# A change to a kernel

A Trainium2 kernel in raw Bass. Each change is traced through the code before it is run; then its result is given, and at the end why.

## The inputs

The reference program's inputs, by name, type and shape:

~~~text
L0_attn_hidden_states: float32 [4, 1024, 512]
L0_attn_Wq: float32 [512, 512]
L0_attn_Wk: float32 [512, 512]
L0_attn_Wv: float32 [512, 512]
L0_attn_Wo: float32 [512, 512]
L0_attn_bank_weights: float32 [16, 4]
L0_attn_memories: float32 [4, 16, 32, 32]
L0_attn_memory_norms: float32 [4, 16, 32]
L0_ffn_w_gate: float32 [512, 2048]
L0_ffn_w_up: float32 [512, 2048]
L0_ffn_w_down: float32 [2048, 512]
L0_c: float32 [4, 512]
L0_wmod: float32 [512, 3072]
~~~

## The kernel

This version passes the check below. Parts that the changes do not touch are left out, as marked.

~~~python
from contextlib import ExitStack
import concourse.bass as bass
from concourse import mybir
F32 = mybir.dt.float32
F32R = mybir.dt.float32r
BF16 = mybir.dt.bfloat16
U16 = mybir.dt.uint16
ALU = mybir.AluOpType
ACT = mybir.ActivationFunctionType
AX_X = mybir.AxisListType.X
P = 128
D = 512
T = 512
S = T // P
SLOTS = 2
K = D // P
B = 4
NB = 4
DH = 32
HG = P // DH
HALF = P // 2
PAIR = 2
J = 4
# ... lines 24 to 28 left out
QUAD = P // DH
SA, CA, GA, SB, CB, GB = range(6)
def adaln_kernel(nc, x, wqT, woT, bank_w, mem_hd, norm_hd, w_gate, w_up, w_down, cT, wmod, out):
    tokens = x.shape[0]
    NT = tokens // T
    TB = NT // B
    hidden = w_gate.shape[1]
    CHUNKS = hidden // CH
    PASSES = CHUNKS // SLOTS
    NT2 = NT * PASSES
    x1_dram = nc.dram_tensor("x1_scratch", (tokens, D), F32, kind="Internal").ap()
    acc_dram = nc.dram_tensor("acc_scratch", (tokens, D), F32, kind="Internal").ap()
    bits_dram = nc.dram_tensor("xn2_bits_scratch", (NT, T, 2 * D), U16, kind="Internal").ap()
    gate_dram = nc.dram_tensor("gates_scratch", (2, B, D), F32, kind="Internal").ap()
    def tiled(dram):
        return dram.rearrange("(t p s) d -> t p s d", p=P, s=S)
    x_t, x1_t, acc_t, out_t = tiled(x), tiled(x1_dram), tiled(acc_dram), tiled(out)
    with ExitStack() as ctx:
        def sem(name):
            return ctx.enter_context(nc.semaphore(name))
# ... lines 49 to 54 stand in the diff
            wq_hi = sba("wq_hi", [P, K, D], F32R)
            wq_lo = sba("wq_lo", [P, K, D], F32R)
            h1_hi = sba("h1_hi", [P, K, T], F32R)
            h1_lo = sba("h1_lo", [P, K, T], F32R)
            xn1 = sba("xn1", [P, S, D])
            h1_full = sba("h1_full", [P, K, T])
            exp_q = sba("exp_q", [P, 2, T])
            x_ring = sba("x_ring", [P, X_RING, S, D])
            sigma = sba("sigma", [P, K, T])
            sigma_hi = sba("sigma_hi", [P, K, T], F32R)
            sigma_lo = sba("sigma_lo", [P, K, T], F32R)
            mem_hi = sba("mem_hi", [P, K, NB * HALF], F32R)
            mem_lo = sba("mem_lo", [P, K, NB * HALF], F32R)
            banks_r0 = sba("banks_r0", [P, K, NB, P])
            with ExitStack() as setup_only:
                wmod_sb = setup_only.enter_context(nc.sbuf_tensor("wmod_sb", [P, 2, K, D], F32))
            banks_r = [banks_r0, sba("banks_r1", [P, K, NB, P])]
            wq_raw = banks_r0[:].rearrange("p a b c -> p a (b c)")
            combT_hi = [sba(f"combT_hi{i}", [P, K, P], F32R) for i in range(2)]
            combT_lo = [sba(f"combT_lo{i}", [P, K, P], F32R) for i in range(2)]
            combined = sba("combined", [P, K, P])
# ... lines 76 to 82 stand in the diff
            ident = sba("ident", [P, P])
            ones = sba("ones", [P, P])
            norm_raw = sba("norm_raw", [P, K, NB])
            norm_bd = sba("norm_bd", [P, K, DH])
            norm_rows = sba("norm_rows", [P, T])
            bank_sb = sba("bank_sb", [P, K * HG, NB])
            bank_red = sba("bank_red", [P, K * HG])
            active_sum = sba("active_sum", [P, NB])
            bank_gate = sba("bank_gate", [P, K, NB, HG])
            inv_norm = sba("inv_norm", [P, S, K, NB * HG])
            cT_sb = sba("cT_sb", [P, K, B])
            silu_c = sba("silu_c", [P, K, DH])
            gates = sba("gates", [P, 2, P])
            gate_sign = sba("gate_sign", [P, 2, P])
            mod_rows = gate_sign
            first_rows = gates
            ln_raw = sba("ln_raw", [P, 2, S, 6])
            ln_mv = sba("ln_mv", [P, 2, S, 2])
            ln_var = sba("ln_var", [P, 2, S])
            ln_sd = sba("ln_sd", [P, 2, S])
            ln_rstd = sba("ln_rstd", [P, 2, S])
            ln_shift = sba("ln_shift", [P, 2, S])
        def sbb(name, shape, dt=F32):
# ... lines 106 to 118 stand in the diff
        h_act = sbb("h_act", [P, SLOTS, J, T])
        h_abs = sbb("h_abs", [P, J, T])
        pair_hi = sbb("pair_hi", [P, 2, T])
        pair_lo = sbb("pair_lo", [P, 2, T])
        first_wins = sbb("first_wins", [P, 2, T], BF16)
        both_of = sbb("both_of", [P, 2, T], BF16)
        one_each = sbb("one_each", [P, 1, T], BF16)
        keep = sbb("keep", [P, J, T], BF16)
        hs_hi = sbb("hs_hi", [P, J, T], F32R)
        hs_lo = sbb("hs_lo", [P, J, T], F32R)
        y = over_x1[:, 0]
# ... lines 130 to 136 stand in the diff
        small_in, norm_in, wq_in, wo_in = map(sem, ("small_in", "norm_in", "wq_in", "wo_in"))
        wmod_in = [sem(f"wmod_in{i}") for i in range(6)]
        x_in = [sem(f"x_in{i}") for i in range(X_RING)]
        gates_out, ga_in, x1_out, bits_out = map(sem, ("gates_out", "ga_in", "x1_out", "bits_out"))
        ident_zero, ident_ready, consts_ready, setup_dve = map(sem, (
            "ident_zero", "ident_ready", "consts_ready", "setup_dve"))
        silu_c_ready, mods_mm, rows_mm, rows_done, gates_mm, active_mm, mods_ready, gates_ready = map(sem, (
            "silu_c_ready", "mods_mm", "rows_mm", "rows_done", "gates_mm", "active_mm", "mods_ready", "gates_ready"))
        gate_sign_done, gate_abs_done, norm_bd_ready = map(sem, ("gate_sign_done", "gate_abs_done", "norm_bd_ready"))
# ... lines 146 to 151 left out
        xn1_done, t1_done, h1_full_done, h1_hi_done, h1_lo_done = map(sem, (
            "xn1_done", "t1_done", "h1_full_done", "h1_hi_done", "h1_lo_done"))
        q_done, exp_done, neg_done, sigma_done, sigma_hi_done, sigma_lo_done = map(sem, (
            "q_done", "exp_done", "neg_done", "sigma_done", "sigma_hi_done", "sigma_lo_done"))
# ... lines 156 to 160 left out
        wo_done, attn_scaled_done, x1_done = map(sem, ("wo_done", "attn_scaled_done", "x1_done"))
        xn2_done, bits_done = map(sem, ("xn2_done", "bits_done"))
        w_in = [sem(f"w_in{i}") for i in range(3 * CHUNKS)]
        w_hi_done, w_lo_dve, w_lo_pool = map(sem, ("w_hi_done", "w_lo_dve", "w_lo_pool"))
        bits_in, bits_joined, h2_done, h2_hi_done, h2_lo_done = map(sem, (
            "bits_in", "bits_joined", "h2_done", "h2_hi_done", "h2_lo_done"))
# ... lines 167 to 171 left out
        block = ctx.enter_context(nc.Block())
        def w_dram(c, m):
            cols = slice(c * CH, (c + 1) * CH)
            if m == 2:
                return w_down[cols, :].rearrange("(p j) d -> p j d", j=J)
            return (w_gate, w_up)[m].rearrange("(k p) i -> p k i", p=P)[:, :, cols]
        def w_stage(c, m):
            return y if (c, m) == (1, 1) else w_raw[:].rearrange("p (a b) -> p a b", b=CH)
        def w_split_views(c, m):
# ... lines 181 to 187 stand in the diff
        RANK = {cm: i for i, cm in enumerate(SPLITS)}
        DVE_SPLITS = 4
        def w_lo_wait(eng, cm):
            if RANK[cm] < DVE_SPLITS:
                eng.wait_ge(w_lo_dve, RANK[cm] + 1)
            else:
                eng.wait_ge(w_lo_pool, RANK[cm] + 1 - DVE_SPLITS)
        LAST_ITEM = 2 * NT2 - 1
        LAST_HALVES = [slice(0, T // 2), slice(T // 2, T)]
# ... lines 197 to 199 left out
        def _(sp):
            with nc.allow_non_contiguous_dma(reason="16-byte rows of small tables"):
                sp.dma_start(cT_sb[:], cT.rearrange("(p k) b -> p k b", k=K)).then_inc(small_in, 16)
                wmod_k = wmod.rearrange("(p k) (i n) -> p i k n", k=K, n=D)
                def load_mod(block_, place_):
                    sp.dma_start(place_, wmod_k[:, block_]).then_inc(wmod_in[block_], 16)
                load_mod(SA, wmod_sb[:, 0])
                sp.dma_start(x_ring[:, place(0)], x_t[0]).then_inc(x_in[place(0)], 16)
                load_mod(CA, wmod_sb[:, 1])
# ... lines 209 to 215 stand in the diff
                sp.wait_ge(rows_mm, QUAD)
                load_mod(GB, wmod_sb[:, 0])
                sp.wait_ge(gate_ready, 1)
                load_mod(SB, xn2[:])
                sp.wait_ge(gates_mm, 2 * QUAD)
                sp.dma_start(x_ring[:, place(2)], x_t[2]).then_inc(x_in[place(2)], 16)
            sp.wait_ge(gates_ready, 1)
            for q in range(QUAD):
                sp.dma_start(gate_dram[:, :, q * P:(q + 1) * P].rearrange("g b d -> b g d"),
                             gates[DH * q:DH * q + B]).then_inc(gates_out, 16)
            sp.wait_ge(gates_out, 16 * QUAD)
            for b in range(B):
# ... lines 228 to 233 stand in the diff
            def store_bits(t):
                sp.wait_ge(bits_done, 4 * t + 4)
                sp.dma_start(bits_dram[t].rearrange("(s p) c -> p s c", p=P), xn2_bits).then_inc(bits_out, 16)
            def load_bits(t2, half, tile=None):
                tile = t2 if tile is None else tile
                sp.dma_start(bitsT.rearrange("p k h n -> p (k h) n"), bits_dram[tile][:, half * D:(half + 1) * D],
                             transpose=True).then_inc(bits_in, 16)
            def load_w(cm):
# ... lines 242 to 249 stand in the diff
                if t + 2 < NT:
                    sp.wait_ge(xn2_done, 4 * t)
# ... lines 252 to 276 stand in the diff
            def store_y(dst, tile, t2):
                sp.wait_ge(y_done, 4 * t2 + 4)
                sp.dma_start(dst[tile], y).then_inc(y_out, 16)
                sp.wait_ge(y_out, 16 * (t2 + 1))
# ... lines 281 to 286 stand in the diff
                sp.wait_ge(bits_joined, 4 * t + 6)
                load_bits(t + 1, 1)
                store_y(acc_t, t - 1, t - 1)
                load_y(x1_t, t)
                sp.wait_ge(bits_joined, 4 * t + 8)
                load_bits(t + 2, 0)
            t = NT - 2
            sp.wait_ge(bits_joined, 4 * t + 6)
            load_bits(t + 1, 1)
# ... lines 296 to 298 left out
            load_bits(NT, 0, tile=0)
            t = NT - 1
            sp.wait_ge(w_lo_pool, 2)
            load_w(SPLITS[6])
            sp.wait_ge(bits_joined, 4 * t + 6)
            load_bits(NT, 1, tile=0)
            sp.wait_ge(w_lo_pool, 3)
            load_w(SPLITS[7])
# ... lines 307 to 309 left out
            load_bits(NT + 1, 0, tile=1)
            for i in (8, 9, 10):
                sp.wait_ge(w_lo_pool, i - DVE_SPLITS)
                load_w(SPLITS[i])
            t = NT
            sp.wait_ge(bits_joined, 4 * t + 6)
            load_bits(t + 1, 1, tile=1)
            sp.wait_ge(w_lo_pool, 11 - DVE_SPLITS)
            load_w(SPLITS[11])
# ... lines 319 to 321 left out
            load_bits(t + 2, 0, tile=2)
            with sp.Fori(NT + 1, NT2 - 2) as t:
                sp.wait_ge(bits_joined, 4 * t + 6)
                load_bits(t + 1, 1, tile=t - NT + 1)
# ... lines 326 to 328 left out
                load_bits(t + 2, 0, tile=t - NT + 2)
            t = NT2 - 2
            sp.wait_ge(bits_joined, 4 * t + 6)
            load_bits(t + 1, 1, tile=t - NT + 1)
# ... lines 333 to 342 left out
        def _(pool):
# ... lines 344 to 347 left out
            def sigma_low(t, first=False):
                if not first:
                    pool.wait_ge(comb_done, 4 * t)
                for g in range(K):
                    pool.wait_ge(sigma_hi_done, 4 * t + g + 1)
                    nc.gpsimd.tensor_tensor(sigma_lo[:, g], sigma[:, g], sigma_hi[:, g].bitcast(F32),
                                            ALU.subtract).then_inc(sigma_lo_done, 1)
                pool.wait_ge(sigma_lo_done, 4 * t + 4)
            def h1_low(t, blocks):
                for k in blocks:
# ... lines 358 to 365 stand in the diff
            def tile(t, first=False, last=False):
                for s in range(S):
                    u = 4 * t + s
                    r = banks_r[s % 2][:].rearrange("p k n c -> p (k n c)").rearrange(
                        "p (b n c) -> p b n c", n=NB, c=HALF)
                    for i in range(2):
                        blocks = slice(i * K, (i + 1) * K)
                        pool.wait_ge(banks_r_done, 4 * u + 2 * i + 2)
                        nc.gpsimd.tensor_tensor(r[:, blocks, 0:2], r[:, blocks, 0:2], r[:, blocks, 2:4],
                                                ALU.add).then_inc(half_sum_done, 1)
                    pool.wait_ge(half_sum_done, 2 * u + 2)
                    if not (first and s == 0):
# ... lines 378 to 385 stand in the diff
                    sigma_low(t + 1)
            pool.wait_ge(wq_in, 16)
            for g in range(K):
                cols = slice(g * P, (g + 1) * P)
                nc.gpsimd.tensor_copy(wq_hi[:, :, cols], wq_raw[:, :, cols]).then_inc(wq_hi_ready, 1)
            sigma_low(0, first=True)
            pool.wait_ge(wo_hi_ready, 1)
            for g in range(K):
                ins = nc.gpsimd.tensor_tensor(wo_lo[:, g], set_up_stage[:, g], wo_hi[:, g].bitcast(F32), ALU.subtract)
# ... lines 395 to 399 left out
            def split_w(cm):
                hi, lo, raw = w_split_views(*cm)
                pool.wait_ge(w_hi_done, RANK[cm] + 1)
                for k in range(K):
                    ins = nc.gpsimd.tensor_tensor(lo[:, k], raw[:, k], hi[:, k].bitcast(F32), ALU.subtract)
                ins.then_inc(w_lo_pool, 1)
            def hs_low(n):
                for j in range(J):
                    pool.wait_ge(hs_hi_done, 4 * n + j + 1)
                    nc.gpsimd.tensor_tensor(hs_lo[:, j], h_abs[:, j], hs_hi[:, j].bitcast(F32),
                                            ALU.subtract).then_inc(hs_lo_done, 1)
            def hs_low_last(half):
                toks = LAST_HALVES[half]
                for j in range(J):
                    pool.wait_ge(hs_hi_done, 4 * (LAST_ITEM + half) + j + 1)
                    nc.gpsimd.tensor_tensor(h2_lo[:, j, toks], h_abs[:, j, toks], h2_hi[:, j, toks].bitcast(F32),
                                            ALU.subtract).then_inc(hs_lo_done, 1)
            def tile_b(t2, last=False):
                hs_low(2 * t2 - 1)
                hs_low(2 * t2)
                if not last:
                    h2_low(t2 + 1)
            split_w(SPLITS[4])
            hs_low(0)
            h2_low(1)
            split_w(SPLITS[5])
# ... lines 426 to 429 left out
            split_w(SPLITS[6])
            hs_low(2 * t2)
            split_w(SPLITS[7])
            h2_low(t2 + 1)
            t2 = NT
            hs_low(2 * t2 - 1)
            split_w(SPLITS[8])
            split_w(SPLITS[9])
            hs_low(2 * t2)
            split_w(SPLITS[10])
            h2_low(t2 + 1)
            split_w(SPLITS[11])
# ... lines 442 to 444 left out
            for half in range(2):
                hs_low_last(half)
        @block.scalar
        def _(act):
# ... lines 449 to 451 left out
            def normalize(t, which, dst, done):
                act.wait_ge(shift_done[which], t + 1)
                for s in range(S):
                    nc.scalar.activation(dst[:, s], x_ring[:, place(t), s], ACT.Identity,
                                         bias=ln_shift[:, which, s:s + 1],
                                         scale=ln_rstd[:, which, s:s + 1]).then_inc(done, 1)
# ... lines 458 to 460 left out
            def h1_split(t, first=False, before_last=lambda: None, part=None):
# ... lines 462 to 468 left out
                def hi(k):
                    act.wait_ge(h1_full_done, 4 * t + k + 1)
                    nc.scalar.activation(h1_hi[:, k], h1_full[:, k], ACT.Copy).then_inc(h1_hi_done, 1)
                if part != 1:
                    full(0)
                    if first:
                        hi(0)
# ... lines 476 to 478 left out
                    if not first:
                        act.wait_ge(q_done, 4 * t)
                        hi(0)
                    hi(1)
                if part != 0:
                    full(2)
                    hi(2)
                    full(3)
                    before_last()
                    hi(3)
            def split_bits(t, blocks):
                for s in blocks:
                    act.wait_ge(xn2_done, 4 * t + s + 1)
                    if s == 0:
                        act.wait_ge(bits_out, 16 * t)
                    words = xn2[:, s].bitcast(U16).rearrange("p (k d h) -> p k h d", k=K, h=2)
                    nc.scalar.activation(xn2_bits[:, s].rearrange("p (k h d) -> p k h d", k=K, h=2), words,
                                         ACT.Copy).then_inc(bits_done, 1)
            def sigma_exp(t, g, first=False):
                act.wait_ge(q_done, 4 * t + g + 1)
                if not (first and g < 2):
                    act.wait_ge(sigma_done, 4 * t + g - 1)
# ... lines 501 to 503 left out
            def sigma_high(t, g):
                act.wait_ge(sigma_done, 4 * t + g + 1)
# ... lines 506 to 527 left out
            normalize(0, 0, xn1, xn1_done)
# ... lines 529 to 532 left out
            def memories_high():
                act.wait_ge(mem_bd_ready, 1)
                nc.scalar.activation(mem_hi[:], xn2[:, :, 0:NB * HALF], ACT.Copy).then_inc(mem_hi_ready, 1)
# ... lines 536 to 545 left out
            def tile(t, first=False, last=False):
                for s in range(S):
# ... lines 548 to 551 left out
                    if s == 0:
                        norm_copy(t)
                        if not last:
                            ln_sqrt(t + 1, 0)
                            normalize(t + 1, 0, xn1, xn1_done)
                    if first and s in (1, 3):
                        copy_row(s // 2)
                    if s == 1:
                        if first or last:
                            transposed()
                        else:
                            h1_split(t + 1, before_last=transposed, part=0)
                        if not first:
                            ln_sqrt(t - 1, 1)
                    if s == 2:
                        if last:
# ... lines 568 to 589 stand in the diff
                if last:
                    h2_rest()
                else:
                    sigma_all(t + 1, between=h2_rest, before_high=lambda: combT_high(4 * t + 3, 1))
            def split_w(cm):
                hi, _, raw = w_split_views(*cm)
                act.wait_ge(w_in[RANK[cm]], 16)
                nc.scalar.activation(hi[:], raw, ACT.Copy).then_inc(w_hi_done, 1)
            def join_h2(t2, tile, k):
                is_first = isinstance(t2, int) and t2 == 0
                bits = bitsT_first[:, k] if is_first else bitsT[:, k % 2]
                if k == 0 and not is_first:
                    act.wait_ge(h2_lo_done, 4 * t2)
                act.wait_ge(bits_in, 32 * t2 + 16 * (k // 2) if not is_first else 16)
                nc.scalar.activation(h2_raw[:, k].bitcast(U16).rearrange("p (n h) -> p h n", h=2), bits,
                                     ACT.Copy).then_inc(bits_joined, 1)
                act.wait_ge(bits_joined, 4 * t2 + k + 1)
# ... lines 607 to 615 stand in the diff
            act.wait_ge(mods_ready, 2)
            with act.Fori(1, NT - 1) as t:
                tile(t)
            tile(NT - 1, last=True)
            combT_high(4 * NT - 1, 1)
            def hs_high(n, first=False):
                if not first:
                    act.wait_ge(down_done, 4 * n)
                for j in range(J):
                    act.wait_ge(kept_done, 4 * n + j + 1)
                    nc.scalar.activation(hs_hi[:, j], h_abs[:, j], ACT.Copy).then_inc(hs_hi_done, 1)
            def hs_high_last(half):
                if half == 0:
                    act.wait_ge(up_done, 8 * NT2)
                toks = LAST_HALVES[half]
                for j in range(J):
                    act.wait_ge(kept_done, 4 * (LAST_ITEM + half) + j + 1)
                    nc.scalar.activation(h2_hi[:, j, toks], h_abs[:, j, toks], ACT.Copy).then_inc(hs_hi_done, 1)
# ... lines 634 to 643 left out
            def item(n, cc, between={}, started=0):
                if started == 0:
                    silu(n, 0)
                for j in range(J):
                    if started <= j + 1 < J:
                        silu(n, j + 1)
                    absolute(n, cc, j)
                    if j in between:
                        between[j]()
            def tile_b(t2, tile=None, last=False):
                def join(k):
                    return lambda: join_h2(t2 + 1, tile, k)
                hs_high(2 * t2 - 1)
                item(2 * t2, 0, {} if last else {0: join(0), 1: join(1)})
                hs_high(2 * t2)
                item(2 * t2 + 1, 1, {} if last else {0: join(2), 1: join(3)})
                if not last:
                    act.wait_ge(up_done, 8 * t2 + 8)
                    h2_high(t2 + 1)
            last_tile = NT - 1
            silu(0, 0, first=True)
# ... lines 665 to 687 stand in the diff
            with act.Fori(1, NT - 1) as t2:
                tile_b(t2, t2 + 1)
            t2 = NT - 1
            hs_high(2 * t2 - 1)
            item(2 * t2, 0, {0: lambda: join_h2(NT, 0, 0), 1: lambda: join_h2(NT, 0, 1)})
            act.wait_ge(up_done, 8 * t2 + 4)
            split_w(SPLITS[6])
            hs_high(2 * t2)
            item(2 * t2 + 1, 1, {0: lambda: split_w(SPLITS[7]), 1: lambda: join_h2(NT, 0, 2),
                                 2: lambda: join_h2(NT, 0, 3)})
            act.wait_ge(up_done, 8 * t2 + 8)
            h2_high(t2 + 1)
            t2 = NT
            hs_high(2 * t2 - 1)
            item(2 * t2, 0, {0: lambda: split_w(SPLITS[8]), 1: lambda: join_h2(NT + 1, 1, 0),
                             2: lambda: split_w(SPLITS[9]), 3: lambda: join_h2(NT + 1, 1, 1)})
            hs_high(2 * t2)
            item(2 * t2 + 1, 1, {0: lambda: split_w(SPLITS[10]), 1: lambda: join_h2(NT + 1, 1, 2),
                                 2: lambda: join_h2(NT + 1, 1, 3)})
            act.wait_ge(up_done, 8 * t2 + 8)
            h2_high(t2 + 1)
            act.wait_ge(down_done, 4 * (2 * t2))
            split_w(SPLITS[11])
# ... lines 711 to 713 left out
            for half in range(2):
                hs_high_last(half)
        @block.vector
        def _(dve):
# ... lines 718 to 738 left out
            def h1_low(t, k):
                dve.wait_ge(h1_hi_done, 4 * t + k + 1)
                nc.vector.tensor_tensor(h1_lo[:, k], h1_full[:, k], h1_hi[:, k].bitcast(F32),
                                        ALU.subtract).then_inc(h1_lo_done, 1)
            def sigma_of(t, g):
                dve.wait_ge(exp_done, 4 * t + g + 1)
                nc.vector.scalar_tensor_tensor(out=sigma[:, g], in0=bank[g][:], scalar=0.0, in1=exp_q[:, g % 2],
                                               op0=ALU.max, op1=ALU.add).then_inc(sigma_done, 1)
            nc.vector.memset(silu_c[:], 0.0)
            nc.vector.memset(ones[:], 1.0).then_inc(consts_ready, 1)
            nc.vector.memset(xn2[:], 0.0)
# ... lines 750 to 760 left out
            def wq_low(g):
                cols = slice(g * P, (g + 1) * P)
                dve.wait_ge(wq_hi_ready, g + 1)
                nc.vector.tensor_tensor(wq_lo[:, :, cols], wq_raw[:, :, cols], wq_hi[:, :, cols].bitcast(F32),
                                        ALU.subtract).then_inc(wq_lo_ready, 1)
# ... lines 766 to 770 left out
            dve.wait_ge(norm_in, 48)
            link(nc.vector.tensor_reduce(bank_red[:], bank_sb[:], AX_X, ALU.max))
            nc.vector.tensor_tensor(bank_sb[:], bank_sb[:], bank_red[:].unsqueeze(2).broadcast_to([P, K * HG, NB]),
                                    ALU.subtract).then_inc(bank_shifted, 1)
# ... lines 775 to 777 left out
            mem_bd = xn2[:, :, 0:NB * HALF].rearrange("p k (n h e) -> p k n h e", n=NB, h=PAIR)
            norm_cols = norm_bd[:, :, 0:NB * HG].rearrange("p k (b n h) -> p k b n h", b=PAIR, n=NB)
            gate_cols = bank_gate[:].rearrange("p k n h -> p (k n h)").rearrange(
                "p (b n h) -> p b n h", n=NB, h=PAIR)
            for hh in range(HG):
                rows = slice(DH * hh, DH * hh + DH)
# ... lines 784 to 792 left out
            link(nc.vector.tensor_tensor(bank_sb[:], bank_sb[:],
                                         bank_red[:].unsqueeze(2).broadcast_to([P, K * HG, NB]), ALU.mult))
            dve.wait_ge(active_mm, 1)
            link(nc.vector.tensor_reduce(active_sum[:],
                                         bank[5][:, 0:K * NB].rearrange("p (k n) -> p n k", k=K), AX_X, ALU.add))
            link(nc.vector.tensor_scalar(active_sum[:], active_sum[:], NORM_EPS, None, ALU.is_ge))
            by_head = gate_cols.rearrange("p b n h -> p b h n")
            for h in range(PAIR):
                ins = nc.vector.tensor_tensor(by_head[:, :, h], bank_sb[:, h::PAIR],
                                              active_sum[:].unsqueeze(1).broadcast_to([P, PAIR * K, NB]), ALU.mult)
            link(ins)
            sigma_of(0, 0)
            for hh in range(HG):
                rows = slice(DH * hh, DH * hh + DH)
                pair, h = hh // PAIR, hh % PAIR
                gated = gate_cols[rows, pair::PAIR, :, h].unsqueeze(3).broadcast_to([DH, K, NB, DH])
                ins = nc.vector.tensor_tensor(mem_bd[rows, :, :, h, :], mem_raw[rows], gated, ALU.mult)
# ... lines 810 to 816 left out
            nc.vector.tensor_tensor(mem_lo[:], xn2[:, :, 0:NB * HALF], mem_hi[:].bitcast(F32),
                                    ALU.subtract).then_inc(gate_ready, 1)
            sigma_of(0, 3)
            for i in range(2):
                dve.wait_ge(gates_mm, QUAD * (i + 1))
                nc.vector.tensor_scalar(gate_sign[:, i], bank[4 + i][:, 0:P], 0.0, 0.5, ALU.is_ge,
                                        ALU.subtract).then_inc(gate_sign_done, 1)
# ... lines 824 to 832 left out
            def late_stats(tp, sp_, u):
                dve.wait_ge(x1_done, u + 1)
                ln_stats(tp, 1, sp_, bn2_done)
            def attn_rest(tp, sp_, u, between=lambda: None, stats=True):
# ... lines 837 to 844 left out
                nc.vector.tensor_tensor(xs, o[:], xs, ALU.add).then_inc(x1_done, 1)
                if stats:
                    late_stats(tp, sp_, u)
            def combT_low(u, par):
                dve.wait_ge(combT_hi_done, u + 1)
                nc.vector.tensor_tensor(combT_lo[par][:].rearrange("p k n -> p (k n)"), bank[4 + par][:],
                                        combT_hi[par][:].rearrange("p k n -> p (k n)").bitcast(F32),
                                        ALU.subtract).then_inc(combT_lo_done, 1)
            def split_w_low(cm):
                hi, lo, raw = w_split_views(*cm)
                dve.wait_ge(w_hi_done, RANK[cm] + 1)
                nc.vector.tensor_tensor(lo[:], raw, hi[:].bitcast(F32), ALU.subtract).then_inc(w_lo_dve, 1)
            def invert_norms(t, part):
# ... lines 858 to 862 left out
                found = bank[6][:].rearrange("p (s g c) -> p s g c", s=S, g=K)[:, subs, :, 0:NB * HG]
# ... lines 864 to 866 left out
            def scale_banks(u, s, first=False):
# ... lines 868 to 870 left out
                scaled = banks_r[s % 2][:].rearrange("p k n c -> p (k n c)").rearrange(
                    "p (g i b a e) -> p g i b a e", g=2, i=2, b=PAIR, e=DH)
                r = inv_norm[:, u % S].rearrange("p (g i) (b a) -> p g i b a", g=2, b=PAIR)
                for g in range(K):
                    dve.wait_ge(banks_done, 4 * u + g + 1)
                    nc.vector.tensor_tensor(
                        scaled[:, g // 2, :, g % 2],
                        bank[g][:].rearrange("p (i a e) -> p i a e", i=2, e=DH),
                        r[:, g // 2, :, g % 2].unsqueeze(3).broadcast_to([P, 2, NB * PAIR, DH]),
                        ALU.mult).then_inc(banks_r_done, 1)
            def tile(t, x_wait=None, first=False, last=False):
# ... lines 882 to 911 left out
                    next_scalars()
                    scale_banks(u, 0)
                invert_norms(t, 1)
                if first:
                    next_scalars()
                scale_banks(u + 1, 1, first)
                if first:
                    combT_low(u, 0)
# ... lines 920 to 927 stand in the diff
                scale_banks(u + 2, 0, first)
                if not first:
                    ln_scalars(t - 1, 1)
                if first:
# ... lines 932 to 943 stand in the diff
            def hidden_act(n, cc, j):
                dve.wait_ge(silu_done, 4 * n + j + 1)
                dve.wait_ge(up_done, 4 * n + j + 1)
                nc.vector.tensor_tensor(h_act[:, cc, j], bank[2 * (j % 2) + 1][:], silu_g[:, j % 2],
                                        ALU.mult).then_inc(h_done, 1)
            MASK_STEPS = 10
            def sparsify(n, cc, between=lambda: None, toks=slice(0, T), half=0):
                tl = toks.stop - toks.start
                def step(ins):
                    ins.then_inc(mask_step, 1)
                def done(i):
                    dve.wait_ge(mask_step, MASK_STEPS * (n + half) + i)
                even, odd = h_abs[:, 0:J:2, toks], h_abs[:, 1:J:2, toks]
# ... lines 957 to 971 left out
                step(nc.vector.tensor_tensor(kept[:, 0:J:2], both, firsts, ALU.add))
# ... lines 973 to 975 left out
                for j in range(J):
# ... lines 977 to 986 left out
            def tile_b(t2, last=False):
                for cc in range(SLOTS):
                    n = 2 * t2 + cc
                    for j in range(J):
# ... lines 991 to 993 left out
                    if last and cc == 1:
                        for half in range(2):
                            sparsify(n, cc, toks=LAST_HALVES[half], half=half)
                    else:
                        sparsify(n, cc)
            split_w_low(SPLITS[1])
# ... lines 1000 to 1008 left out
            split_w_low(SPLITS[2])
            hidden_act(0, 0, 2)
            split_w_low(SPLITS[3])
            hidden_act(0, 0, 3)
            sparsify(0, 0, between=lambda: hidden_act(1, 1, 0))
            for j in range(1, J):
# ... lines 1015 to 1021 left out
        def _(pe):
# ... lines 1023 to 1026 left out
            def mod_row(block_, staged, to, done):
                pe.wait_ge(wmod_in[block_], 16)
                for k in range(K):
                    for q in range(QUAD):
                        ins = nc.tensor.matmul(to[DH * q:DH * (q + 1), 0:P], silu_c[:, k],
# ... lines 1032 to 1051 left out
            def q_block(t, g, first=False):
                if not first:
                    pe.wait_ge(banks_r_done, 4 * (4 * t - 1) + g + 1)
                for k in range(K):
                    if g == 0:
                        pe.wait_ge(h1_lo_done, 4 * t + k + 1)
# ... lines 1058 to 1060 left out
            def norm_products(t):
                for g in range(K):
                    nc.tensor.matmul(bank[7][DH * g:DH * (g + 1), :], norm_bd[:, g], sigma[:, g],
# ... lines 1064 to 1069 left out
            def banks_of(t, s, between=lambda: None):
                u = 4 * t + s
                toks = slice(s * P, (s + 1) * P)
                for two in range(2):
# ... lines 1074 to 1077 left out
                    for i in range(2):
                        g = 2 * two + i
                        cols = slice(i * T // 2, (i + 1) * T // 2)
# ... lines 1081 to 1090 left out
            def comb_transpose(u, par, first=False):
                pe.wait_ge(comb_done, u + 1)
                if not first:
                    pe.wait_ge(x1_done, u - 1)
                for g in range(K):
                    ins = nc.tensor.transpose(bank[4 + par][:, g * P:(g + 1) * P], combined[:, g], ident[:])
                ins.then_inc(combT_done, 1)
            def wo_product(u, par, blocks=range(K)):
                if blocks[0] == 0:
                    pe.wait_ge(combT_lo_done, u + 1)
                for g in blocks:
                    ins = mm3(bank[4 + par][:], (combT_hi[par][:, g], combT_lo[par][:, g]),
                              (wo_hi[:, g], wo_lo[:, g]), g == 0, g == K - 1)
                if blocks[-1] == K - 1:
# ... lines 1105 to 1114 left out
            for g in range(K):
                pe.wait_ge(wq_lo_ready, g + 1)
                q_block(0, g, first=True)
                if g == 0:
                    pe.wait_ge(norm_in, 48)
                    nc.tensor.matmul(bank[5][:, 0:K * NB], ones[:], norm_raw[:].rearrange("p k n -> p (k n)"),
# ... lines 1121 to 1124 left out
            def tile(t, first=False, last=False):
# ... lines 1126 to 1128 left out
                pe.wait_ge(sigma_done, 4 * t + 4)
# ... lines 1130 to 1133 left out
                if first:
                    mod_row(SB, xn2, bank[7], rows_mm)
# ... lines 1136 to 1154 left out
                wo_product(u, 0, blocks=(0, 1))
# ... lines 1156 to 1158 left out
                wo_product(u, 0, blocks=(2, 3))
# ... lines 1160 to 1179 left out
            def gate_or_up(t2, cc, chunk, j, m, first=False):
                n = 2 * t2 + cc
                hi, lo = (gate_w, up_w)[m][cc]
# ... lines 1183 to 1186 left out
                for k in range(K):
                    if cc == 0 and j == 0 and m == 0:
                        pe.wait_ge(h2_lo_done, 4 * t2 + k + 1)
                    ins = mm3(bank[2 * (j % 2) + m][:], (hi[:, k, j], lo[:, k, j]),
                              (h2_hi[:, k], h2_lo[:, k]), k == 0, k == K - 1)
                ins.then_inc((gate_done, up_done)[m], 1)
            def gate_up(t2, cc, chunk):
                for j in range(J):
# ... lines 1195 to 1200 left out
            def down(t2, cc, chunk, first=False, last=False):
                n = 2 * t2 + cc
                hi, lo = (h2_hi, h2_lo) if last else (hs_hi, hs_lo)
                w_lo_wait(pe, (chunk, 2))
                if cc == 0 and first:
                    pe.wait_ge(x1_done, 4 * NT)
                elif cc == 0:
                    pe.wait_ge(y_done, 4 * t2)
                for s in range(S):
                    for j in range(J):
# ... lines 1211 to 1215 left out
                        ins = mm3(bank[4 + s][:], (hi[:, j, cols], lo[:, j, cols]),
                                  (down_w[cc][0][:, j], down_w[cc][1][:, j]),
                                  cc == 0 and j == 0, cc == SLOTS - 1 and j == J - 1)
# ... lines 1219 to 1242 left out
_INS = ["x", "wqT", "woT", "bank_w", "mem_hd", "norm_hd", "w_gate", "w_up", "w_down", "cT", "wmod"]
def kernel(**inputs):
# ... lines 1245 to 1248 left out
    a = {n: _np.asarray(v) for n, v in inputs.items()}
    x = a["L0_attn_hidden_states"]
    b, s, d = x.shape
    mem, norm = a["L0_attn_memories"], a["L0_attn_memory_norms"]
    nb, h, dh, _ = mem.shape
    laid = {
        "x": x.reshape(b * s, d),
        "wqT": a["L0_attn_Wq"].T,
        "woT": a["L0_attn_Wo"].T,
# ... lines 1258 to 1265 stand in the diff
    }
    nc = _bacc.Bacc("TRN2", target_bir_lowering=False, num_devices=1)
    arrays, args = {}, []
    for name in _INS:
        v = _np.ascontiguousarray(laid[name])
        arrays[f"in_{name}_dram"] = v
        args.append(nc.dram_tensor(f"in_{name}_dram", v.shape, _mybir.dt.from_np(v.dtype), kind="ExternalInput").ap())
    out = nc.dram_tensor("out_dram", (b * s, d), _mybir.dt.float32, kind="ExternalOutput").ap()
    adaln_kernel(nc, *args, out)
    r = _run(nc, [arrays], core_ids=[0])
    return r.results[0]["out_dram"].reshape(b, s, d)
~~~

## The check

Each version is built for the chip and then run in the instruction-level simulator with its race detector on. The run must end, and the outputs must be finite and agree with the reference within bounds. A version can fail by a data race, a semaphore race, a deadlock, NaN or inf, wrong values, a read of memory that it has not written, or a refusal by the build. The simulator fills memory that was never written with NaN and refuses most reads of bytes that still belong to an earlier tile.

## Change 1, to the kernel above

~~~diff
--- before.py
+++ after.py
@@ -49,6 +49,8 @@
         bank = [ctx.enter_context(nc.psum_tensor(f"bank{i}", [P, 512], F32)) for i in range(8)]
         w_raw = ctx.enter_context(nc.sbuf_tensor("w_raw", [P, K * CH], F32))
         mods = ctx.enter_context(nc.sbuf_tensor("mods", [P, 4, K, B], F32))
+        gate_w, up_w, down_w = [None] * SLOTS, [None] * SLOTS, [None] * SLOTS
+        gate_w[0] = [ctx.enter_context(nc.sbuf_tensor(f"gate_w0_{half}", [P, K, J, P], F32R)) for half in ("hi", "lo")]
         with ExitStack() as phase_a:
             def sba(name, shape, dt=F32):
                 return phase_a.enter_context(nc.sbuf_tensor(name, shape, dt))
@@ -76,7 +78,7 @@
             wo_hi = sba("wo_hi", [P, K, D], F32R)
             wo_lo = sba("wo_lo", [P, K, D], F32R)
             ga_all = sba("ga_all", [P, B, D])
-            mem_raw = sba("mem_raw", [P, K, NB, DH])
+            mem_raw = combined[:].rearrange("p k (n e) -> p k n e", n=NB)
             xn2 = sba("xn2", [P, S, D])
             set_up_stage = sba("set_up_stage", [P, S, D])
             xn2_bits = set_up_stage[:].bitcast(U16)
@@ -106,13 +108,12 @@
             return ctx.enter_context(nc.sbuf_tensor(name, shape, dt))
         def in_halves(name, shape):
             return [sbb(f"{name}_hi", shape, F32R), sbb(f"{name}_lo", shape, F32R)]
-        gate_w, up_w, down_w = [None] * SLOTS, [None] * SLOTS, [None] * SLOTS
-        gate_w[0] = in_halves("gate_w0", [P, K, J, P])
         up_w[0] = in_halves("up_w0", [P, K, J, P])
+        gate_w[1] = in_halves("gate_w1", [P, K, J, P])
         h2_raw = sbb("h2_raw", [P, K, T])
-        h2_hi = sbb("h2_hi", [P, K, T], F32R)
         with ExitStack() as first_tile:
             bitsT_first = first_tile.enter_context(nc.sbuf_tensor("bitsT_first", [P, K, 2, T], U16))
+        h2_hi = sbb("h2_hi", [P, K, T], F32R)
         h2_lo = sbb("h2_lo", [P, K, T], F32R)
         silu_g = sbb("silu_g", [P, 2, T])
         over_x1 = sbb("over_x1", [P, 2, S, D])
@@ -130,7 +131,6 @@
         over_x1_rest = over_x1[:, 1]
         gb_row = over_x1_rest[:, 0]
         bitsT = over_x1_rest[:, 1:3].bitcast(U16).rearrange("p k (h n) -> p k h n", h=2)
-        gate_w[1] = in_halves("gate_w1", [P, K, J, P])
         up_w[1] = in_halves("up_w1", [P, K, J, P])
         down_w[0] = in_halves("down_w0", [P, J, D])
         down_w[1] = in_halves("down_w1", [P, J, D])
@@ -181,7 +181,7 @@
             hi, lo = (gate_w, up_w, down_w)[m][c % SLOTS]
             raw = w_stage(c, m)
             if m < 2:
-                raw = raw.rearrange("q k (p j) -> q k j p", j=J)
+                raw = raw.rearrange("q k (j p) -> q k j p", j=J)
             return hi, lo, raw
         SPLITS = [(0, 0), (0, 1), (1, 0), (1, 1), (0, 2), (1, 2),
                   (2, 0), (2, 1), (3, 0), (3, 1), (2, 2), (3, 2)]
@@ -209,7 +209,7 @@
                 sp.dma_start(wq_raw, wqT.rearrange("(k p) n -> p k n", p=P)).then_inc(wq_in, 16)
                 sp.dma_start(bank_sb[:], bank_w.partition_broadcast(P)).then_inc(norm_in, 16)
                 sp.dma_start(norm_raw[:], norm_hd.rearrange("(k p) n -> p k n", p=P)).then_inc(norm_in, 16)
-                sp.dma_start(mem_raw[:], mem_hd.rearrange("(k p) n e -> p k n e", p=P)).then_inc(norm_in, 16)
+                sp.dma_start(mem_raw, mem_hd.rearrange("(k p) n e -> p k n e", p=P)).then_inc(norm_in, 16)
                 load_mod(GA, x_ring[:, place(2)])
                 sp.dma_start(set_up_stage[:], woT.rearrange("(k p) n -> p k n", p=P)).then_inc(wo_in, 16)
                 sp.dma_start(x_ring[:, place(1)], x_t[1]).then_inc(x_in[place(1)], 16)
@@ -228,6 +228,7 @@
                 sp.dma_start(ga_all[:, b], gate_dram[0, b].partition_broadcast(P)).then_inc(ga_in, 16)
             sp.wait_ge(wa_lo, 1)
             load_mod(CB, set_up_stage[:])
+            sp.dma_start(w_stage(0, 0), w_dram(0, 0)).then_inc(w_in[RANK[0, 0]], 16)
             def store_x1(t):
                 sp.wait_ge(x1_done, 4 * t + 4)
                 sp.dma_start(x1_t[t], x_ring[:, place(t)]).then_inc(x1_out, 16)
@@ -242,8 +243,7 @@
                 sp.dma_start(w_stage(*cm), w_dram(*cm)).then_inc(w_in[RANK[cm]], 16)
             for t in range(1, NT):
                 if t == NT - 1:
-                    sp.wait_ge(sigma_done, 4 * NT)
-                    sp.wait_ge(x1_out, 16 * (t - 1))
+                    sp.wait_ge(h1_lo_done, 4 * NT)
                     sp.dma_start(bitsT_first[:].rearrange("p k h n -> p (k h) n"), bits_dram[0],
                                  transpose=True).then_inc(bits_in, 16)
                 store_x1(t - 1)
@@ -252,25 +252,22 @@
                     sp.wait_ge(x1_out, 16 * t)
                     sp.dma_start(x_ring[:, place(t + 2)], x_t[t + 2]).then_inc(x_in[place(t + 2)], 16)
                 if t == 1:
-                    load_w((0, 0))
-                if t == NT - 1:
                     sp.wait_ge(w_lo_dve, 1)
                     load_w((0, 1))
+                if t == NT - 1:
                     sp.wait_ge(xn2_done, 4 * t)
                     sp.wait_ge(x1_out, 16 * t)
                     load_w((1, 1))
+                    sp.wait_ge(w_lo_dve, 2)
+                    load_w((1, 0))
                 store_bits(t - 1)
-            sp.wait_ge(w_lo_dve, 2)
-            load_w((1, 0))
             store_x1(NT - 1)
+            sp.wait_ge(x1_out, 16 * NT)
+            load_bits(1, 0)
             store_bits(NT - 1)
             sp.wait_ge(w_lo_dve, 3)
             load_w((0, 2))
-            sp.wait_ge(w_lo_pool, 1)
-            load_w((1, 2))
             sp.wait_ge(w_lo_dve, 4)
-            sp.wait_ge(x1_out, 16 * NT)
-            load_bits(1, 0)
             def load_y(src, tile):
                 sp.dma_start(y, src[tile]).then_inc(y_in, 16)
                 sp.dma_start(gb_row, gate_dram[1, tile // TB].partition_broadcast(P)).then_inc(y_in, 16)
@@ -281,6 +278,8 @@
             load_y(x1_t, 0)
             sp.wait_ge(bits_joined, 6)
             load_bits(1, 1)
+            sp.wait_ge(w_lo_pool, 1)
+            load_w((1, 2))
             sp.wait_ge(bits_joined, 8)
             load_bits(2, 0)
             with sp.Fori(1, NT - 2) as t:
@@ -358,8 +357,8 @@
                     pool.wait_ge(h1_hi_done, 4 * t + k + 1)
                     nc.gpsimd.tensor_tensor(h1_lo[:, k], h1_full[:, k], h1_hi[:, k].bitcast(F32),
                                             ALU.subtract).then_inc(h1_lo_done, 1)
-            def h2_low(t2):
-                for k in range(K):
+            def h2_low(t2, blocks=range(K)):
+                for k in blocks:
                     pool.wait_ge(h2_hi_done, 4 * t2 + k + 1)
                     nc.gpsimd.tensor_tensor(h2_lo[:, k], h2_raw[:, k], h2_hi[:, k].bitcast(F32),
                                             ALU.subtract).then_inc(h2_lo_done, 1)
@@ -378,8 +377,8 @@
                         pool.wait_ge(combT_done, u)
                     nc.gpsimd.tensor_tensor(combined[:].rearrange("p k (b c) -> p (k b) c", c=HALF), r[:, :, 0], r[:, :, 1],
                                             ALU.add).then_inc(comb_done, 1)
-                    if last and s == 1:
-                        h2_low(0)
+                    if last and s < 2:
+                        h2_low(0, (s,))
                     if not last and s in (1, 2):
                         h1_low(t + 1, (2 * s - 2, 2 * s - 1))
                 if not last:
@@ -568,22 +567,26 @@
                             transposed()
                         else:
                             h1_split(t + 1, before_last=transposed, part=None if first else 1)
-                        if not first:
+                        if not first and not last:
                             normalize(t - 1, 1, xn2, xn2_done)
                     if s == 3:
-                        if not first:
+                        if not first and not last:
                             split_bits(t - 1, (0, 1))
                         transposed()
+                        if last:
+                            split_bits(t - 1, (0, 1))
                     if last and s == 0:
+                        for k in (0, 1):
+                            join_h2(0, 0, k)
+                            h2_high(0, (k,))
+                        split_w(SPLITS[1])
+                    if last and s in (1, 2):
+                        join_h2(0, 0, s + 1)
+                        h2_high(0, (s + 1,))
+                    if last and s == 2:
+                        normalize(t - 1, 1, xn2, xn2_done)
+                    if first and s == 3:
                         split_w(SPLITS[0])
-                        join_h2(0, 0, 0)
-                        join_h2(0, 0, 1)
-                    if last and s == 1:
-                        join_h2(0, 0, 2)
-                        join_h2(0, 0, 3)
-                        h2_high(0)
-                    if last and s == 2:
-                        split_w(SPLITS[1])
                 def h2_rest():
                     if not first:
                         split_bits(t - 1, (2, 3))
@@ -607,9 +610,9 @@
                 b = tile // TB
                 nc.scalar.activation(h2_raw[:, k], h2_raw[:, k], ACT.Identity, bias=mods[:, 2, k, bass.ds(b, 1)],
                                      scale=mods[:, 3, k, bass.ds(b, 1)]).then_inc(h2_done, 1)
-            def h2_high(t2):
-                act.wait_ge(h2_done, 4 * t2 + 4)
-                for k in range(K):
+            def h2_high(t2, blocks=range(K)):
+                for k in blocks:
+                    act.wait_ge(h2_done, 4 * t2 + k + 1)
                     nc.scalar.activation(h2_hi[:, k], h2_raw[:, k], ACT.Copy).then_inc(h2_hi_done, 1)
             tile(0, first=True)
             act.wait_ge(wa_lo, 1)
@@ -665,23 +668,25 @@
             ln_sqrt(last_tile, 1)
             silu(0, 1, first=True)
             normalize(last_tile, 1, xn2, xn2_done)
-            act.wait_ge(x1_done, 4 * NT)
             split_w(SPLITS[2])
             absolute(0, 0, 0, first=True)
             split_bits(last_tile, (0, 1))
             silu(0, 2)
             absolute(0, 0, 1, first=True)
             split_bits(last_tile, (2, 3))
+            act.wait_ge(x1_done, 4 * NT)
             split_w(SPLITS[3])
             silu(0, 3)
             absolute(0, 0, 2, first=True)
             absolute(0, 0, 3, first=True)
             act.wait_ge(bits_out, 16 * NT)
             split_w(SPLITS[4])
+            join_h2(1, 1, 0)
+            join_h2(1, 1, 1)
             silu(1, 0)
             silu(1, 1)
             hs_high(0, first=True)
-            item(1, 1, {j: lambda j=j: join_h2(1, 1, j) for j in range(J)}, started=2)
+            item(1, 1, {0: lambda: join_h2(1, 1, 2), 1: lambda: join_h2(1, 1, 3)}, started=2)
             act.wait_ge(up_done, 8)
             h2_high(1)
             split_w(SPLITS[5])
@@ -920,8 +925,6 @@
                 else:
                     attn_rest(t - 1, 3, u - 1, between=lambda: combT_low(u, 0))
                     dve.wait_ge(bn2_done, 4 * t)
-                if last:
-                    split_w_low(SPLITS[0])
                 if not first:
                     ln_aggregate(t - 1, 1, ag2_done)
                     ln_variance(1)
@@ -932,12 +935,19 @@
                     dve.wait_ge(ga_in, 16 * B)
                 attn_rest(t, 0, u, between=lambda: combT_low(u + 1, 1), stats=False)
                 scale_banks(u + 3, 1, first)
+                if last:
+                    dve.wait_ge(h2_lo_done, 2)
+                    for k in (2, 3):
+                        dve.wait_ge(h2_hi_done, k + 1)
+                        nc.vector.tensor_tensor(h2_lo[:, k], h2_raw[:, k], h2_hi[:, k].bitcast(F32),
+                                                ALU.subtract).then_inc(h2_lo_done, 1)
                 late_stats(t, 0, u)
                 attn_rest(t, 1, u + 1, between=lambda: combT_low(u + 2, 0))
                 if first:
                     dve.wait_ge(mods_mm, 2)
                     nc.vector.tensor_copy(mods[:, 2], mm2[:, 0])
                     nc.vector.tensor_scalar(mods[:, 3], mm2[:, 1], 1.0, None, ALU.add).then_inc(mods_ready, 1)
+                    split_w_low(SPLITS[0])
             for t in range(NT):
                 tile(t, lambda: dve.wait_ge(x_in[place(t + 1)], 16 * ((t + 1) // X_RING + 1)),
                      first=t == 0, last=t == NT - 1)
@@ -1258,8 +1268,8 @@
         "bank_w": a["L0_attn_bank_weights"],
         "mem_hd": mem.transpose(1, 2, 0, 3).reshape(h * dh, nb, dh),
         "norm_hd": norm.transpose(1, 2, 0).reshape(h * dh, nb),
-        "w_gate": a["L0_ffn_w_gate"],
-        "w_up": a["L0_ffn_w_up"],
+        "w_gate": a["L0_ffn_w_gate"].reshape(d, -1, P, J).transpose(0, 1, 3, 2).reshape(d, -1),
+        "w_up": a["L0_ffn_w_up"].reshape(d, -1, P, J).transpose(0, 1, 3, 2).reshape(d, -1),
         "w_down": a["L0_ffn_w_down"],
         "cT": a["L0_c"].T,
         "wmod": a["L0_wmod"],
~~~

### Trace

1. The hunks in order.
- `gate_w[0]` (hi and lo) moves before phase A.
- `mem_raw` becomes a view of `combined`.
- Phase B order becomes `up_w0, gate_w1, h2_raw`, then `bitsT_first` over `h2_hi`, then `h2_lo`. `gate_w[1]` leaves its later place.
- The `(p j)` view becomes `(j p)`, and the host permutes `w_gate` and `w_up`.
- The mem DMA destination becomes `mem_raw`.
- SP loads (0,0) into `w_raw` after `wa_lo`.
- SP waits `h1_lo_done` before `bitsT_first`, and loses `x1_out, 16 * (t - 1)`. (0,1) is loaded at t=1; (1,1) and (1,0) at NT-1. `load_bits(1, 0)` goes ahead of `store_bits(NT - 1)`, and (1,2) goes later.
- `h2_low` and `h2_high` take blocks. Pool does blocks 0 and 1, DVE does 2 and 3 (`h2_lo_done`).
- Act reorders joins, splits, `normalize` and `split_bits`. The `x1_done, 4 * NT` wait moves later, and joins for tile 1 come earlier.
- DVE's `split_w_low(SPLITS[0])` moves to tile 0.

2. Space. CH must be 512, because `w_stage` uses `y` ([P,4,512]) and `w_raw` interchangeably. X_RING is taken as 3. Phase A big tensors: wq 16K, h1 16K, xn1 8K, h1_full 8K, exp_q 4K, x_ring 24K, sigmas 24K, mem hi/lo 8K, banks_r0 8K, banks_r1 8K, combT 8K, combined 2K, wo 16K, ga_all 8K, xn2 8K, set_up_stage 8K. That is 174K = 178176 bytes. The small tables are 512+512+64+512+2048+256+64+16+256+1024+64+512+1024+1024+192+64+128 = 8272. With w_raw 8192, mods 256 and gate_w0 16384, the total is 211280. The Trainium skill's SBUF page leaves about 208 KiB = 212992. It fits by about 1,500 bytes; the folded 2K of `mem_raw` makes the difference.

3. Phase B is at most the same size as before. Offsets in KiB after gate_w0, phase B over phase A:
- up_w0 0-16 over wq; gate_w1 16-32 over h1_hi/lo; h2_raw 32-40 over xn1.
- h2_hi and bitsT_first 40-48 over h1_full.
- h2_lo 48-56 over exp_q (48-52) and x_ring slot 0, s=0,1 (52-56).
- silu_g 56-60; over_x1 60-76, exactly x_ring slots 1 and 2.
- up_w1 133-149; down_w0 149-165; down_w1 165-181.

4. Does `mem_raw` in `combined` collide with the staging? `wmod_sb` is 16K and covers banks_r1 8K plus combT 8K. `combined` starts after it. The DMA is the first writer and `norm_in, 48` covers it. Pool's first write of `combined` follows bank products that use `mem_hi`, which comes from `mem_bd`. Closed.

5. Do the weight columns still match? The host turns each 512 group from (p j) into (j p), and the view reads `(j p) -> j p`. Element (j,p) is the original p*4+j. `w_down` keeps `(p j)`. Values agree.

6. Could the early (0,0) split deadlock? SP issues the load before the tile loop. Act splits at tile 0, s==3, DVE lowers at the end of tile 0, and SP waits `w_lo_dve, 1` at t=1. No edge returns. gate_w0 now overlays nothing. Closed.

7. `bitsT_first` over h1_full: SP waits `h1_lo_done, 4 * NT`. Each low op reads `h1_full` after its high part, so all its readers are covered. Then act runs `join_h2(0, 0, k)` and `h2_high(0, (k,))`. The block written, 2K at k, is the block just read, and join waits `bits_joined`. Closed.

8. `h2_lo_done`: Pool makes 1 and 2; DVE waits for 2 and makes 3 and 4. Pool's next increment needs `h2_hi_done` 5, which act issues after `up_done, 8`, which needs PE to have used all four. Ordered.

9. Which tile sits in which ring slot at the end? `place` is left out. The passing code tells: it staged (1,1) in `y` (slot 1) after `xn2_done, 4 * t` and `x1_out, 16 * t` with t=NT-1, so slot 1 held tile NT-2. It wrote `bitsT_first` (then over slot 0) during the last tile, after `x1_out, 16 * (t - 1)`, so slot 0 held NT-3. Tile NT-1 is therefore in slot 2.

10. h2_lo blocks 2 and 3 cover slot 0, s=0,1. The DMA `store_x1(NT - 3)` reads slot 0 and is issued at t=NT-2. In that iteration `if t + 2 < NT` is false, so its `x1_out` is not awaited there. At t=NT-1 the wait `sp.wait_ge(x1_out, 16 * (t - 1))` is gone. DVE writes `h2_lo[:, 2]` after `h2_lo_done` 2 and `h2_hi_done` 3. Those rest on `bits_in` 16, issued by SP before any wait on that store. Later issue on SP does not show the earlier store finished: the DMA page says completion is not FIFO per issuing engine. On the printed lines the order is missing, though the time gap is wide.

11. `load_bits(1, 0)` writes `bitsT`, which is `over_x1_rest[:, 1:3]`, offsets 70-74: slot 2, s=1,2, tile NT-1's x1. SP now runs `store_x1(NT - 1)` (waits `x1_done, 4 * NT`), waits `x1_out, 16 * NT`, and at once issues the transpose DMA. `load_bits` has no wait of its own.

12. Who else reads slot 2? Act's `normalize(last_tile, 1, xn2, xn2_done)` reads `x_ring[:, place(t), s]` for s=0..3, after `shift_done`, `silu(0, 0)`, `ln_sqrt` and `silu(0, 1)`. Does anything make SP wait for it? Before the change, `store_bits(NT - 1)` waited `bits_done, 4 * t + 4` = 4*NT ahead of the load. Each bit split follows its `xn2_done`, so all the reads had ended. Now that call follows the load.

13. The other SP waits before the load: `xn2_done, 4 * t` with t=NT-1 covers tiles up to NT-2. `w_lo_dve, 2` comes from DVE's `split_w_low(SPLITS[1])`, whose act half is at s==0 of the last tile. `bits_done` 4*(NT-1) covers NT-2. `x1_done` 4*NT precedes the LN statistics of that block, and `x1_out` concerns only the store. None covers `xn2_done` 4*NT. The DMA write and act's read have no order.

14. Does the SP order hang? `w_lo_dve, 2` holds back `store_bits(NT - 2)`. Act needs `bits_out, 16 * (NT - 1)` only in `split_bits(last_tile, ...)`, after its `split_w(SPLITS[1])`, so DVE can pass. `split_w(SPLITS[2])` targets old h1 space, whose PE reads ended with the last q block; `split_w(SPLITS[3])` over wo still follows `x1_done, 4 * NT`. No cycle in the printed lines.

15. Weighing. Two overlays lost their ordering wait: DVE's h2_lo blocks 2,3 against the x1 store of NT-3, and the transpose into `bitsT` against the last `normalize`. The second is the firmer, since a whole wait on tile NT-1's readers vanished. If the values were spoiled, that would follow the same unordered access. The forecast is a data race in SBUF.

Verdict before the run: it fails with a data race (chance of passing: 10 in 100).

### Result

The version failed with a data race.

~~~text
RaceCondition: Single-core race (core 0)
WRITE(over_x1) without proper synchronization with prior op READ(x_ring) which is Activation instruction #330, but this WRITE is only synchronized with Activation instructions through #326. The current op is SDMA packets on HWDGE queue of SP (qSPDynamicHW) engines 0,1,2,3,4,5,6,7,8,9,10,11,12,13,14,15 (#48 on engine 0).
Prior Instruction I-1255 : ACT Activation out=[dt.float32@xn2_set+512:[[2048, 128], [1, 512]]] in=[dt.float32@x_ring_set+4608:[[6144, 128], [1, 512]], dt.float32@ln_shift_set+5:[[8, 128], [1, 1]], dt.float32@ln_rstd_set+5:[[8, 128], [1, 1]], 0] func=ActivationFunctionType.Identity  update:S[xn2_done]++1
Current Instruction I-137 :  SP DmaTransposeAnt wait:S[x1_out]>=128 out=[dt.uint16@over_x1_set+5120:[[8192, 128], [512, 4], [1, 512]]] in=[dt.uint16@xn2_bits_scratch_set+524288:[[1024, 512], [1, 512]]] tile_src_rows=16 tile_src_cols=128  update:S[bits_in]+=16
~~~

## Trying a fix

Steps 11 to 13 found it. Offset 4608 is slot 2, s=1, read by Activation #330; over_x1+5120 in uint16 is the same row; x1_out 128 is 16 * NT, NT=8. SP needs xn2_done 4 * NT, which also covers the statistics through shift_done.

~~~diff
--- before.py
+++ after.py
@@ -264,4 +264,5 @@
             store_x1(NT - 1)
             sp.wait_ge(x1_out, 16 * NT)
+            sp.wait_ge(xn2_done, 4 * NT)
             load_bits(1, 0)
             store_bits(NT - 1)
~~~

The wait puts every last `normalize` read before the transpose and keeps `load_bits(1, 0)` ahead of `store_bits(NT - 1)`. Act reaches that count without a later SP load, so no cycle shows. The overlay of step 10 looks ordered: the `bitsT_first` packets follow the NT-3 store's reads on each ring, and `bits_in` counts all 16. The later reordered joins and loads, not yet run, remain the risk, a modest one. Chance of passing: 82 in 100.

The patched version passed the check.

The pass confirms that the wait removes the reported race and that no other fault hidden behind it shows; the patched version was not run on a chip. The patch cures the fault and keeps `load_bits(1, 0)` ahead of `store_bits(NT - 1)`. It gives up the overlap of that transpose with the last `normalize`. A count of `4 * NT - 1` would already cover rows 1 and 2, so the s=3 completion is slight extra order.

## Why change 1 failed

The deciding rule is that a wait on the old data's store does not by itself order a compute engine's read of the same bytes. In the starting kernel `store_bits(NT - 1)` stood before the load, and its `bits_done, 4 * t + 4` came after all of the normalizations. The Trainium skill's architecture overview calls unsynced concurrent access to the same memory a real hazard, so a chip could normalize transposed bits as x1 (not run).

The trace in hindsight. Steps 11 to 13 decided it, with the exact buffer, reader and lost `bits_done` wait.

Step 10 is false in "On the printed lines the order is missing". `store_x1(NT - 3)` only reads slot 0, and the `bitsT_first` transpose follows it on the same queue. Within one ring, a later packet's write comes after an earlier packet's read; the Trainium skill's DMA page likewise says that a later descriptor's completion guarantees that earlier ones have finished reading. `bits_in` 16 therefore covers that read if both use all 16 engines, as is likely. Step 15 is right that a wait was dropped at both overlays, but it is false in counting the first as unordered: only the second lost its order.

The patched version keeps step 10's lines and passed. Step 9 inferred the left-out `place`; the message confirms slot 2 for tile NT-1. The pass settles the space and deadlock doubts for the build and simulator.

To carry over. When a DMA into an overlaid buffer is moved ahead of a store, check whether that store's wait was the only one covering the last readers of the old contents.
